# A change to a kernel

A Trainium2 kernel in raw Bass. Each change is traced through the code before it is run; then its result is given, and at the end why.

## The inputs

From the reference program:

~~~python
kernel_name = 'mk_xattn_ffn_d2_seqx_r4_04dcb5'
~~~

The reference program's inputs, by name, type and shape:

~~~text
x: float32 [1, 2048, 256]
ctx_768: float32 [1, 1601, 192]
L0_xattn_Wq: float32 [256, 512]
L0_xattn_Wk: float32 [192, 512]
L0_xattn_Wv: float32 [192, 512]
L0_xattn_Wo: float32 [512, 256]
L0_xattn_bo: float32 [256]
L0_ffn_W_exp: float32 [256, 1024]
L0_ffn_b_exp: float32 [1024]
L0_ffn_up_weights: float32 [10, 512, 2, 2]
L0_ffn_up_bias: float32 [1024]
L0_ffn_down_weights: float32 [10, 512, 2, 2]
L0_ffn_W_con: float32 [1024, 256]
L0_ffn_b_con: float32 [256]
L0_ffn_down_bias: float32 [256]
L1_xattn_Wq: float32 [256, 512]
L1_xattn_Wk: float32 [192, 512]
L1_xattn_Wv: float32 [192, 512]
L1_xattn_Wout: float32 [512, 256]
L1_xattn_bout: float32 [256]
L1_ffn_wqkv: float32 [2, 256, 1536]
L1_ffn_q_scale: float32 [2, 64]
L1_ffn_k_scale: float32 [2, 64]
L1_ffn_wo: float32 [2, 512, 256]
L1_ffn_ln_g: float32 [2, 256]
L1_ffn_ln_b: float32 [2, 256]
L1_ffn_w1: float32 [2, 256, 1364]
L1_ffn_b1: float32 [2, 1364]
L1_ffn_w2: float32 [2, 682, 256]
L1_ffn_b2: float32 [2, 256]
~~~

## The kernel

This version passes the check below. Parts that the changes do not touch are left out, as marked.

~~~python
import numpy as np
import concourse.bass as bass
from concourse import mybir
from contextlib import ExitStack
F32 = mybir.dt.float32
F32R = mybir.dt.float32r
BF16 = mybir.dt.bfloat16
ALU = mybir.AluOpType
ACT = mybir.ActivationFunctionType
AX = mybir.AxisListType
P = 128
NQ = 2048
D = 256
DT = D // P
NC_ = 1601
DC = 192
HEADS, DH = 8, 64
INNER = HEADS * DH
PAIRS = HEADS // 2
CH = 512
NCH = NQ // CH
KT = -(-NC_ // P)
LASTK = NC_ - (KT - 1) * P
EPS = 1e-5
HID0 = 4 * D
HT0 = HID0 // P
# ... lines 27 to 32 left out
NEG = -1e30
def key_rows(t):
    return P if t < KT - 1 else LASTK
# ... lines 36 to 47 left out
    def sb(self, name, shape, dt=F32):
        return self.stack.enter_context(self.nc.sbuf_tensor(f"{self.tag}_{name}", shape, dt))
    def ps(self, name, shape, dt=F32):
        return self.stack.enter_context(self.nc.psum_tensor(f"{self.tag}_{name}", shape, dt))
    def sem(self, name):
        self.sems.append(self.nc.alloc_semaphore(f"{self.tag}_{name}"))
        return self.sems[-1]
    def block(self):
        return self.stack.enter_context(self.nc.Block())
class Norm:
    def __init__(self, s, src, dst, ones_mean, eps, banks, source_ready=None):
        self.src, self.dst, self.ones_mean, self.eps, self.banks = src, dst, ones_mean, eps, banks
# ... lines 60 to 97 left out
    def square(self, act, c):
# ... lines 99 to 101 left out
        act.activation(self.sq[:, c % 2, :, :], self.dst[:, :, self.chunk(c)], ACT.Square).then_inc(self.squared, 1)
    def root(self, act, c):
# ... lines 104 to 106 left out
        act.activation(self.std[:, c % 2, :], self.var_ps[:, c % self.banks, :], ACT.Sqrt,
                       bias=self.eps[:, 0:1]).then_inc(self.std_done, 1)
# ... lines 109 to 113 left out
    def scale_all(self, pool):
        for c in range(NCH):
            pool.wait_ge(self.rstd_done, c + 1)
            pool.wait_ge(self.squared, c + 1)
            part = self.dst[:, :, self.chunk(c)]
            pool.tensor_tensor(part, part, self.rstd[:, c % 2:c % 2 + 1, :].broadcast_to([P, DT, CH]),
                               ALU.mult).then_inc(self.normed, 1)
def norm_phase(nc, tag, src, dst, ones_mean, eps):
    with Scope(nc, tag) as s:
        norm = Norm(s, src, dst, ones_mean, eps, 2)
        block = s.block()
        @block.tensor
        def _(pe):
            norm.mean(pe, 0)
            for c in range(1, NCH):
                norm.mean(pe, c)
                norm.variance(pe, c - 1)
            norm.variance(pe, NCH - 1)
        @block.scalar
        def _(act):
            for c in range(NCH):
                norm.square(act, c)
                norm.root(act, c)
        @block.vector
        def _(dve):
            norm.centre(dve, 0)
            for c in range(1, NCH):
                norm.centre(dve, c)
                norm.invert(dve, c - 1)
            norm.invert(dve, NCH - 1)
# ... lines 144 to 160 stand in the diff
        for g in range(TX // 4):
# ... lines 162 to 168 stand in the diff
            c, rest = divmod(n - lag, DT)
            return c if rest == 0 and 0 <= c < NCH else None
        block = s.block()
        @block.sync
# ... lines 173 to 178 stand in the diff
            pool.memset(ones_mean[:, :], 1.0 / D).then_inc(consts, 1)
            pool.memset(ones64[:, :], 1.0).then_inc(consts, 1)
            pool.memset(eps[:, :], EPS).then_inc(consts, 1)
            pool.wait_ge(ident_zero, 1)
            pool.affine_select(out=ident[:, :], in_=ident[:, :], compare_op=ALU.not_equal, fill=1.0,
                               base=0, pattern=[[-1, P]], channel_multiplier=1).then_inc(consts, 1)
            norm.scale_all(pool)
        @block.tensor
        def _(pe):
            pe.wait_ge(consts, 4)
            for n, (src, k, rows, tiles) in enumerate(groups):
# ... lines 190 to 196 stand in the diff
                    a = xin[:, t, k * P:k * P + rows] if src == "x" else cin[0:toks, t, k * P:k * P + rows]
                    last = pe.transpose(tp[0:rows, n % 4, j, 0:toks], a, ident[0:toks, 0:toks])
                last.then_inc(turned, 1)
                if due(n, 3) is not None:
                    norm.mean(pe, due(n, 3))
                if due(n, 5) is not None:
# ... lines 203 to 210 stand in the diff
        @block.vector
        def _(dve):
            for n, (src, k, rows, tiles) in enumerate(groups):
                dve.wait_ge(turned, n + 1)
                t0, toks = tiles[0][0] * P, sum(m for _, m in tiles)
                dst = resid if src == "x" else ctx_t
                dve.tensor_copy(dst[0:rows, k, t0:t0 + toks],
                                tp[0:rows, n % 4, :, :].rearrange("p j q -> p (j q)")[:, 0:toks]).then_inc(taken, 1)
                if due(n, 3) is not None:
                    norm.centre(dve, due(n, 3))
                if due(n, 6) is not None:
                    norm.invert(dve, due(n, 6))
KCOLS = [(0, CH), (CH, CH), (2 * CH, CH), (3 * CH, NC_ - 3 * CH)]
MCOLS = [(0, 400), (400, 400), (800, 400), (1199, 402)]
KEYW = NC_ + 1
# ... lines 226 to 231 stand in the diff
AHEAD = 3
MIDWAY = .5
KD_STEPS = (2, 2, 2, 1)
# ... lines 235 to 238 left out
def attention_order():
    units = lambda p, u: [("project", p, u, 0), ("split", p, u, 0)]
    query = lambda g: units(g // NCH, 4 + g % NCH) if g < CHUNKS else []
    maxima = lambda g: [("max", g, qt, j) for j in range(4) for qt in range(4)]
    def group(g):
        p, u = divmod(g - 1, NCH)
        keys = units(p + 1, u) if p + 1 < PAIRS else []
        m = maxima(g)
        out = m[:2] + keys[:1] + m[2:3] + keys[1:]
        if keys:
            out += [("half", p + 1, u, 0)] + m[3:4] + [("low", p + 1, u, 0)]
        else:
            out += m[3:4]
        q = query(g + 1)
        return out + m[4:12] + q[:1] + m[12:13] + q[1:] + m[13:] + [("gather", g, 0, 0)]
    def spread(few, many):
        out, left = [], list(few)
        for n, op in enumerate(many):
            while left and len(few) - len(left) <= n * len(few) / len(many):
# ... lines 258 to 271 stand in the diff
        stream += m[:1] + [("turn", g - 1, 0, 0)] * (g > 1) + m[1:]
        ends.append(len(stream))
    stream.append(("turn", CHUNKS - 1, 0, 0))
    ends.append(len(stream))
    sent = 0
    def fill(tiles):
        nonlocal sent
        g = int(tiles + AHEAD) // KT
        lo, hi = ([0] + ends + [ends[-1]])[min(g, len(ends)):][:2]
        while sent < lo + (hi - lo) * (tiles + AHEAD - g * KT) / KT and sent < len(stream):
# ... lines 282 to 286 left out
    for n in range(STEPS + 2):
        g, t = divmod(n, KT)
# ... lines 289 to 291 left out
        if t in VALUES_AFTER and (g or t > 1):
# ... lines 293 to 295 left out
            if valued % KT == 0:
                out.append(("evacuate", valued // KT - 1, 0, 0))
            fill(n + 1)
        if g and g < CHUNKS:
            if t == SUMS_AFTER:
                out.append(("sums", g - 1, 0, 0))
            if t in INVERT_AT:
                out.append(("invert", g - 1, INVERT_AT.index(t), 0))
            if t == DIVIDE_AT:
# ... lines 305 to 313 stand in the diff
        kd_hi = [s.sb(f"kd_hi{b}", [P, KEYW], F32R) for b in range(2)]
        kd_lo = [s.sb(f"kd_lo{b}", [P, KEYW], F32R) for b in range(2)]
        k_back = s.sb("k_back", [P, 2, CH])
        kd = s.sb("kd", [P, CH])
        v = s.sb("v", [P, KT, INNER])
        probs = s.sb("probs", [P, PBUFS, 2, CH])
        psum_p = s.sb("psum_p", [P, 2, 2, CH])
        av_sb = s.sb("av_sb", [P, 2, CH])
        s_sb = s.sb("s_sb", [P, 2, CH])
        o_sb = s.sb("o_sb", [P, 2, CH])
        shift = s.sb("shift", [P, 2, CH], F32R)
        ones_r = s.sb("ones_r", [P, P], F32R)
        mx = s.sb("mx", [P, 2, 8, 4])
        top = s.sb("top", [P, 2, 8])
        negmax_t = s.sb("negmax_t", [8, 2, P], F32R)
# ... lines 329 to 335 stand in the diff
        cast, k_copied, kd_made, kd_halved, kd_done = s.sem("cast"), s.sem("k_copied"), s.sem("kd_made"), s.sem("kd_halved"), s.sem("kd_done")
        topped, turned, shift_in = s.sem("topped"), s.sem("turned"), s.sem("shift_in")
        scored, exped, weighed, summed = s.sem("scored"), s.sem("exped"), s.sem("weighed"), s.sem("summed")
# ... lines 339 to 345 stand in the diff
        order = attention_order()
        units = {op[1:]: n for n, op in enumerate(op for op in order if op[0] == "project")}
        k_units = {op[1:]: n for n, op in enumerate(op for op in order if op[0] == "half")}
        slots, slot_reads, reads, kd_steps = {}, [], 0, 0
        reads_at, kd_at = {}, {}
        for op in order:
            if op[0] == "project":
                slots[op] = len(slot_reads)
                slot_reads.append(None)
            if op[0] == "split":
                here = slots[("project",) + op[1:]]
# ... lines 357 to 360 left out
                else:
                    reads += 1
                    slot_reads[here] = (ring_read, reads)
                    reads_at[("project",) + op[1:]] = reads
# ... lines 365 to 367 left out
            if op[0] in ("max", "turn"):
# ... lines 369 to 373 left out
        def adds_through(n):
            return n // KT * (KT - 1) + max(n % KT, 1)
        def k_block(u):
# ... lines 377 to 386 stand in the diff
                    sp.wait_ge(ring_read, reads_at[op])
                    for h in range(2):
                        sp.dma_start(shift[h * DH:h * DH + 1, g % 2, :].bitcast(F32).rearrange("a (t q) -> a t q", q=P),
                                     negmax_t[4 * h:4 * h + 4, g % 2, :].bitcast(F32)).then_inc(shift_in, 16)
                if kind == "divide":
                    p, c = divmod(g, NCH)
                    sp.wait_ge(outed, g + 1)
                    sp.dma_start(o_dram[p * P:(p + 1) * P, c * CH:(c + 1) * CH], o_sb[:, g % 2, :]).then_inc(o_stored[g % 2], 16)
            for i in range(2):
                sp.wait_ge(o_stored[i], 16 * CHUNKS // 2)
        @block.gpsimd
        def _(pool):
            pool.memset(shift[:, :, :].bitcast(F32), 0.0).then_inc(consts_set, 1)
            pool.memset(ones_r[:, :].bitcast(F32), 1.0).then_inc(consts_set, 1)
            for kind, n, _, _ in order:
                if kind == "scores":
                    g, t = divmod(n, KT)
                    if t == 0:
                        continue
                    rows = key_rows(t)
                    pool.wait_ge(exped, n + 1)
                    if t == 1:
                        if g >= 2:
                            pool.wait_ge(ring_full, slots[("sums", g - 2, 0, 0)] + 1)
                        a = probs[:, (n - 1) % PBUFS, :, :]
                    else:
                        pool.wait_ge(summed, adds_through(n) - 1)
# ... lines 414 to 423 stand in the diff
                    r = slots[op]
                    act.wait_ge(ring_full, r + 1)
                    if u < 4:
                        m = KCOLS[u][1]
                        if u < 3:
                            if (p, u) != (0, 0):
                                act.wait_ge(kd_made, kd_at[(p, u, 0)] - 2)
                            act.activation(k_back[:, u % 2, :], ring[:, r % RINGS, :], ACT.Copy).then_inc(k_copied, 1)
                        act.activation(k_hi[p % 2][:, k_block(u)], ring[:, r % RINGS, 0:m], ACT.Copy).then_inc(cast, 1)
                    else:
                        g = p * NCH + u - 4
                        act.activation(q_hi[g % QBUFS][:, :], ring[:, r % RINGS, :], ACT.Copy).then_inc(cast, 1)
                if kind == "half":
                    m = KCOLS[u][1]
# ... lines 438 to 446 stand in the diff
                    act.wait_ge(scored, n + 1)
                    if n >= PBUFS:
                        act.wait_ge(weighed, n - PBUFS + 1)
                        act.wait_ge(summed, adds_through(n - PBUFS))
                    act.activation(probs[0:rows, n % PBUFS, :, :], st[0:rows, n % 2, :, :], ACT.Exp,
                                   scale=DH ** -0.5).then_inc(exped, 1)
                if kind == "evacuate":
                    g = p
                    act.wait_ge(weighed, (g + 1) * KT)
                    if g >= 2:
                        act.wait_ge(outed, g - 1)
                    act.activation(av_sb[:, g % 2, :], av[:, :], ACT.Copy).then_inc(av_copied, 1)
                if kind == "sums":
                    g, r = p, slots[op]
                    act.wait_ge(ring_full, r + 1)
                    if g >= 2:
                        act.wait_ge(outed, g - 1)
                    act.activation(s_sb[:, g % 2, :], ring[:, r % RINGS, :], ACT.Copy).then_inc(sums_copied, 1)
        @block.vector
        def _(dve):
            for op in order:
                kind, p, u, t = op
                if kind == "split":
                    r = slots[("project", p, u, 0)]
                    bank = ring[:, r % RINGS, :]
                    dve.wait_ge(cast, units[(p, u, 0)] + 1)
                    if u < 4:
                        m = KCOLS[u][1]
                        first = min(m, BACK2)
                        if k_units[(p, u, 0)]:
                            dve.wait_ge(kd_done, k_units[(p, u, 0)])
                        if u == 0:
                            dve.tensor_copy(kd[:, 0:first], bank[:, 0:first]).then_inc(kd_made, 1)
# ... lines 480 to 483 left out
                        if m > first:
                            dve.wait_ge(k_copied, 3 * p + u + 1)
                            dve.tensor_tensor(kd[:, first:m], bank[:, first:m], k_back[:, u % 2, 0:m - first],
# ... lines 487 to 491 left out
                if kind == "low":
                    m = KCOLS[u][1]
# ... lines 494 to 496 left out
                if kind == "max":
# ... lines 498 to 500 left out
                    for h in range(2):
                        dve.wait_ge(ring_full, r + h + 1)
                        dve.reduce_max(mx[:, g % 2, 4 * h + u, t:t + 1], ring[:, (r + h) % RINGS, 0:MCOLS[t][1]],
                                       AX.X).then_inc(ring_read, 1)
                if kind == "gather":
                    g = p
                    dve.wait_ge(ring_read, reads_at[("max", g, 3, 3)])
                    if g >= 2:
                        dve.wait_ge(ring_full, slots[("turn", g - 2, 0, 0)] + 1)
                    dve.reduce_max(top[:, g % 2, :], mx[:, g % 2, :, :], AX.X).then_inc(topped, 1)
                if kind == "turn":
                    g, r = p, slots[op]
                    dve.wait_ge(ring_full, r + 1)
                    if g >= 2:
                        dve.wait_ge(shift_in, 32 * (g - 1))
                    dve.tensor_scalar(negmax_t[:, g % 2, :], ring[0:8, r % RINGS, 0:P], -1.0, None,
                                      ALU.mult).then_inc(ring_read, 1)
                if kind == "invert":
                    g, i = p, u
# ... lines 520 to 532 stand in the diff
            in_place = 0
            def ring_free(r):
                if r >= RINGS:
                    pe.wait_ge(*slot_reads[r - RINGS])
            for op in order:
# ... lines 538 to 567 stand in the diff
                    needed = max(units[(pair, n, 0)] + 1 for n in [4 + c] + list(range(min(t, 3) + 1)))
                    if needed > in_place:
                        in_place = needed
                        pe.wait_ge(cast, needed)
                    c0, m = MCOLS[t]
                    for h in range(2):
                        ring_free(r + h)
                        pe.matmul(ring[:, (r + h) % RINGS, 0:m], q_hi[g % QBUFS][halves[h], u * P:(u + 1) * P],
                                  k_hi[pair % 2][halves[h], c0:c0 + m], start=True, stop=True).then_inc(ring_full, 1)
                if kind == "turn":
                    ring_free(r)
                    pe.wait_ge(topped, p + 1)
                    pe.transpose(ring[0:8, r % RINGS, 0:P], top[:, p % 2, :], ident[:, :]).then_inc(ring_full, 1)
                if kind == "scores":
                    n = p
                    g, kt = divmod(n, KT)
                    pair = g // NCH
                    b = pair % 2
                    rows, keys = key_rows(kt), slice(kt * P, kt * P + key_rows(kt))
                    if n == 0:
                        pe.wait_ge(v_copied, KT)
                    if kt == 0:
                        pe.wait_ge(ring_read, reads_at[("project", pair, 4 + g % NCH, 0)])
# ... lines 591 to 595 left out
                    for i, (a, x) in enumerate(terms):
                        for h in range(2):
                            last = pe.matmul(st[0:rows, n % 2, h, :], a[halves[h], keys], x[halves[h], :],
# ... lines 599 to 606 left out
                if kind == "values":
                    n = p
                    g, kt = divmod(n, KT)
                    rows, pair = key_rows(kt), g // NCH
                    pe.wait_ge(exped, n + 1)
                    if kt == 0 and g:
                        pe.wait_ge(av_copied, g)
                    for h in range(2):
                        cols = slice((2 * pair + h) * DH, (2 * pair + h + 1) * DH)
# ... lines 616 to 618 left out
                if kind == "sums":
                    ring_free(r)
                    pe.wait_ge(summed, (p + 1) * (KT - 1))
# ... lines 622 to 624 left out
                    last.then_inc(ring_full, 1)
class Output:
    def __init__(self, s, o_dram, wo, bo, resid, banks):
        self.o_dram, self.wo, self.bo, self.resid, self.banks = o_dram, wo, bo, resid, banks
# ... lines 629 to 632 left out
        self.w_in = s.sem("o_w_in")
# ... lines 634 to 637 left out
    def load_chunk(self, sp, c):
        if c == 0:
            sp.dma_start(self.w[:, :, :], self.wo.rearrange("(k p) d -> p k d", p=P)).then_inc(self.w_in, 16)
        sp.dma_start(self.o[:, :, c * CH:(c + 1) * CH],
                     self.o_dram[:, c * CH:(c + 1) * CH].rearrange("(k p) q -> p k q", p=P)).then_inc(self.o_in[c], 16)
        if c == 0:
            sp.dma_start(self.bias[:, :], self.bo.rearrange("(k p) -> p k", p=P), allow_slow_non_contiguous=True).then_inc(self.bias_in, 16)
    def product(self, pe, i):
        n, k = divmod(i, PAIRS)
        c, m = divmod(n, DT)
        if i == 0:
            pe.wait_ge(self.w_in, 16)
# ... lines 650 to 653 left out
        last = pe.matmul(self.ps[:, n % self.banks, :], self.w[:, k, m * P:(m + 1) * P], self.o[:, k, c * CH:(c + 1) * CH],
                         start=k == 0, stop=k == PAIRS - 1)
        if k == PAIRS - 1:
            last.then_inc(self.made, 1)
    def add(self, dve, n):
# ... lines 659 to 662 left out
        part = self.resid[:, m, c * CH:(c + 1) * CH]
# ... lines 664 to 670 left out
        block = s.block()
        @block.sync
        def _(sp):
            for c in range(NCH):
                out.load_chunk(sp, c)
            constants.load(sp)
        @block.tensor
        def _(pe):
            per_chunk = DT * PAIRS
            for c in range(NCH + 1):
                for i in range(per_chunk):
                    if c < NCH:
                        out.product(pe, c * per_chunk + i)
                    if c and i == PAIRS:
                        norm.mean(pe, c - 1)
                if c:
                    norm.variance(pe, c - 1)
        @block.scalar
        def _(act):
            for c in range(NCH):
                norm.square(act, c)
                norm.root(act, c)
        @block.vector
        def _(dve):
            for c in range(NCH + 1):
                for m in range(DT):
                    if c < NCH:
                        out.add(dve, DT * c + m)
                    if m == 0 and c:
                        norm.centre(dve, c - 1)
                if c:
                    norm.invert(dve, c - 1)
            constants.convert_sel(dve)
        @block.gpsimd
        def _(pool):
            constants.convert_masks(pool)
            norm.scale_all(pool)
# ... lines 708 to 713 left out
def butterfly_phase(nc, a, ident, w_up, b_up, w_down, b_out, *attended):
    up_w, down_w = a["L0_ffn_up_weights"], a["L0_ffn_down_weights"]
    WD = D + 1
    ROWS = WITHIN * HT0
    with Scope(nc, "fold") as s:
# ... lines 719 to 722 left out
        rows = s.sb("rows", [ROWS, 2, P // 2, 4])
# ... lines 724 to 730 left out
        ring = s.ps("ring", [P, 4, CH])
# ... lines 732 to 734 left out
        ring_full, ring_read, kept, combined = s.sem("ring_full"), s.sem("ring_read"), s.sem("kept"), s.sem("combined")
# ... lines 736 to 739 left out
        block = s.block()
# ... lines 741 to 747 left out
        AHEAD = 16
# ... lines 749 to 771 left out
        def _(sp):
            slow = dict(allow_slow_non_contiguous=True)
            out.load_chunk(sp, 0)
            for d, w in enumerate((up_w, down_w)):
                sp.dma_start(rows[:, d, :, :], w[0:WITHIN].rearrange("s (t k) i j -> (s t) k (i j)", t=HT0)).then_inc(rows_in, 16)
            sp.dma_start(x[1][0][:, :, :], a["L0_ffn_W_con"].rearrange("(t p) d -> p t d", p=P)).then_inc(con_in, 16)
            for d, w in ((1, down_w), (0, up_w)):
                sp.dma_start(big[:, d, :, :], w[WITHIN:].rearrange("s (k p) i j -> (s k) p (i j)", p=P).rearrange("n p e -> p n e"),
                             **slow).then_inc(big_in, 16)
            sp.dma_start(exp[:, :, :], a["L0_ffn_W_exp"].rearrange("(k p) h -> p k h", p=P)).then_inc(exp_in, 16)
            sp.dma_start(pick[:, :, :], a["c_pick"]).then_inc(const_in, 16)
            out.load_chunk(sp, 1)
            sp.dma_start(perm[:, :, :], a["c_perm"]).then_inc(const_in, 16)
            sp.dma_start(x[0][1][:, :, D:WD], a["L0_ffn_b_exp"].rearrange("(t p a) -> p t a", p=P, a=1), **slow).then_inc(bias_in, 16)
            sp.dma_start(upb[:, :], a["L0_ffn_up_bias"].rearrange("(t p) -> p t", p=P), **slow).then_inc(bias_in, 16)
            for i, n in enumerate(("L0_ffn_b_con", "L0_ffn_down_bias")):
                sp.dma_start(biases[:, :, i], a[n].rearrange("(t p) -> p t", p=P), **slow).then_inc(bias_in, 16)
            for c in range(2, NCH):
                out.load_chunk(sp, c)
        @block.tensor
        def _(pe):
# ... lines 793 to 795 left out
            for n in range(IN):
# ... lines 797 to 799 left out
                last.then_inc(ring_full, 1)
# ... lines 801 to 812 left out
            done = AHEAD
            for n, item in enumerate(within):
# ... lines 815 to 825 left out
                src, _ = source(item)
                wd = WD if d == 0 else D
                pe.matmul(ring[:, r % 4, 0:wd], perm[:, st, :], src[:, t, :], start=True, stop=True).then_inc(ring_full, 1)
                for i in range(done, pieces_after(n)):
                    out.product(pe, i)
                done = pieces_after(n)
            for i in range(done, PIECES):
                out.product(pe, i)
            for n in range(IN):
                k, half = divmod(n, 2)
                pe.wait_ge(combined, len(items) if half else len(items) - 4)
# ... lines 837 to 841 left out
        def _(act):
            for m, item in enumerate(items):
                kind, d, st, t = item
                if m >= 4:
                    act.wait_ge(combined, m - 3)
                if m == 0:
                    act.wait_ge(con_in, 16)
                    act.wait_ge(big_in, 32)
                if kind == "within" and m == FIRST:
                    act.wait_ge(factor_done, 1)
                if done_before(item):
                    act.wait_ge(combined, done_before(item))
                elif d == 0:
                    act.wait_ge(ring_read, IN)
                    act.wait_ge(bias_in, 64)
                src, _ = source(item)
                wd = WD if d == 0 else D
                act.activation(tmp[:, m % 4, 0:wd], src[:, t, :], ACT.Copy, scale=factors(item)[0]).then_inc(kept, 1)
        @block.vector
        def _(dve):
            def combine(m, item):
                kind, d, st, t = item
                src, dst = source(item)
                wd = WD if d == 0 else D
                dve.wait_ge(kept, m + 1)
                if kind == "within":
                    n = m - FIRST
                    dve.wait_ge(ring_full, IN + n + 1)
# ... lines 870 to 878 left out
                dve.scalar_tensor_tensor(dst[:, t, :], partner, factors(item)[1], tmp[:, m % 4, 0:wd],
                                         ALU.mult, ALU.add).then_inc(combined, 1)
# ... lines 881 to 892 left out
            for m, item in enumerate(items):
                if m == 8:
                    for n in range(IN):
                        dve.wait_ge(ring_full, n + 1)
                        dve.tensor_copy(x[0][1][:, 2 * n:2 * n + 2, 0:D], ring[:, n, :].rearrange("p (t d) -> p t d", t=2)).then_inc(ring_read, 1)
                if m == 12:
                    dve.wait_ge(turned_done, 1)
                    for i in range(4):
                        dve.tensor_copy(sides[:, :, i, :], turned_w[:, i, :].rearrange("p (s t) -> p s t", t=HT0)).then_inc(sides_done, 1)
# ... lines 902 to 917 left out
            dve.tensor_tensor(b_up[:, :], x[0][0][:, :, D], upb[:, :], ALU.add)
            dve.tensor_tensor(b_out[:, :], biases[:, :, 0], biases[:, :, 1], ALU.add)
            for n in range(IN):
# ... lines 921 to 927 stand in the diff
        up_w = parts("up_w", [P, DT, HID0])
        down_w = parts("down_w", [P, HT0, D])
        x = parts("x", [P, 2, DT, CH])
        g = parts("g", [P, 2, HT0, CH])
# ... lines 932 to 934 left out
        made = s.sem("made")
        gelued = s.sem("gelued")
        out_done = s.sem("out_done")
# ... lines 938 to 946 stand in the diff
                pe.wait_ge(x_split, c + 1)
                for j in range(HT0):
                    if j == 2 and c >= 2:
                        norm.mean(pe, c - 2)
                    n = c * HT0 + j
                    if n >= 4:
                        pe.wait_ge(gelued, n - 3)
                    if c == 0 and j % 4 == 0:
                        pe.wait_ge(w_split, j // 4 + 1)
                    products = [(k, term) for k in range(DT) for term in TERMS]
                    for i, (k, (a, b)) in enumerate(products):
# ... lines 958 to 960 left out
            def down(c):
                for m in range(DT):
# ... lines 963 to 967 left out
                    if n == 0:
                        pe.wait_ge(w_split, 4)
                    products = [(j, term) for j in range(HT0) for term in TERMS]
                    for i, (j, (a, b)) in enumerate(products):
                        if m == 0 and i % len(TERMS) == 0:
                            pe.wait_ge(g_split, c * HT0 + j + 1)
# ... lines 974 to 985 left out
        def _(act):
            for n in range(NCH * HT0):
                c, j = divmod(n, HT0)
                act.wait_ge(made, n + 1)
                if n >= STAGED:
                    act.wait_ge(g_split, n - STAGED + 1)
                act.activation(gel[:, n % STAGED, :], hid[:, n % 4, :], ACT.Gelu, bias=b_up[:, j:j + 1]).then_inc(gelued, 1)
                if c >= 2 and j == HT0 // 2:
                    norm.square(act, c - 2)
                if c >= 2 and j == HT0 - 1:
                    norm.root(act, c - 2)
            for c in range(NCH - 2, NCH):
                norm.square(act, c)
                norm.root(act, c)
        @block.vector
        def _(dve):
            count = 0
            def split(dst, at, src, done):
                nonlocal count
                count += 1
                dve.tensor_copy(dst[0][at], src).then_inc(leading, 1)
                dve.wait_ge(leading, count)
                dve.tensor_tensor(dst[1][at], src, dst[0][at].bitcast(F32), ALU.subtract).then_inc(done, 1)
            def split_x(c):
                if c >= 2:
                    dve.wait_ge(made, (c - 1) * HT0)
                split(x, (slice(None), c % 2), hn[:, :, c * CH:(c + 1) * CH], x_split)
            def add(n):
                c, m = divmod(n, DT)
                dve.wait_ge(out_done, n + 1)
                part = resid[:, m, c * CH:(c + 1) * CH]
                dve.scalar_tensor_tensor(part, ps[:, m, :], b_out[:, m:m + 1], part, ALU.add, ALU.add).then_inc(added, 1)
            split_x(0)
            for i in range(2):
                half = (slice(None), slice(None), slice(i * CH, (i + 1) * CH))
                split(up_w, half, w_up[half], w_split)
            for c in range(NCH + 1):
                if c + 1 < NCH:
                    split_x(c + 1)
                for j in range(HT0):
# ... lines 1026 to 1031 left out
                    if c == 0 and j in (3, 6):
                        half = (slice(None), slice(j // 6 * HT0 // 2, (j // 6 + 1) * HT0 // 2))
# ... lines 1034 to 1044 left out
        def _(pool):
            norm.scale_all(pool)
# ... lines 1047 to 1049 left out
HALF = DH // 2
GROUP = 32
# ... lines 1052 to 1063 left out
def layer_phase(nc, tag, a, l, wqkv, y, y_mid, cst, ident, ones_mean, eps):
    with Scope(nc, tag) as s:
# ... lines 1066 to 1092 left out
        hn = s.sb("hn", [P, DT, CH])
# ... lines 1094 to 1098 left out
        ring = banks[:, 0:2, :]
# ... lines 1100 to 1102 left out
        sem = s.sem
        w_in, v_zero, table_in = sem("w_in"), sem("v_zero"), sem("table_in")
        ring_full, n2_full, st_full, tp_full, av_done = sem("ring_full"), sem("n2_full"), sem("st_full"), sem("tp_full"), sem("av_done")
        n2_part = sem("n2_part")
        raw_copied, squared, v_copied, norm_done = sem("raw_copied"), sem("squared"), sem("v_copied"), sem("norm_done")
        exped, pt_copied, o_copied = sem("exped"), sem("pt_copied"), sem("o_copied")
        clipped, rnormed, sin_done, qk_done = sem("clipped"), sem("rnormed"), sem("sin_done"), sem("qk_done")
        maxed, negged, inverted, p_normed, mid_done = sem("maxed"), sem("negged"), sem("inverted"), sem("p_normed"), sem("mid_done")
# ... lines 1111 to 1116 left out
        block = s.block()
        def st(u):
            at = 2 if u % 2 == 0 else 0
# ... lines 1120 to 1125 left out
        def ring_free(pe, c, pos):
            if pos < 2:
                if isinstance(c, int) and c == 0:
                    return
                pe.wait_ge(mid_done, DT * c + pos - 1)
            else:
                kind, n = RING_USES[pos - 2]
                sem, count = {"P": (squared, UNITS), "V": (v_copied, WPC), "B": (qk_done, UNITS)}[kind]
                pe.wait_ge(sem, count * c + n + 1)
# ... lines 1135 to 1147 left out
        def _(sp):
# ... lines 1149 to 1169 left out
            for c in range(NCH):
# ... lines 1171 to 1173 left out
                for j in range(UNITS):
# ... lines 1175 to 1177 left out
                    for r in range(0, P, HALF):
                        src = r + HALF if r % DH == 0 else r - HALF
# ... lines 1180 to 1185 left out
        def _(pe):
            def project(c, j):
# ... lines 1188 to 1214 left out
            def scores(c, u):
                w, m = divmod(u, PAIRS)
                first = isinstance(c, int) and c == 0
# ... lines 1218 to 1232 left out
            def turn(c, u):
# ... lines 1234 to 1330 left out
        def _(act):
# ... lines 1332 to 1338 left out
            def body(f, b):
# ... lines 1340 to 1364 left out
                for kind, n in MIDDLE:
# ... lines 1366 to 1371 left out
                    if kind == "E" and b is not None:
                        rows = hid_rows(n)
# ... lines 1374 to 1377 left out
                if f is not None:
                    first = isinstance(f, int) and f == 0
# ... lines 1380 to 1404 left out
        def _(dve):
# ... lines 1406 to 1410 left out
            def body(f, b):
# ... lines 1412 to 1433 left out
                    dve.scalar_tensor_tensor(inv_parts[:, :], inv_head[:, :].bitcast(F32), cst["low"][:, 0:1], norm,
                                             ALU.mult, ALU.add).then_inc(inv_split, 1)
# ... lines 1436 to 1462 left out
                if f is not None:
# ... lines 1464 to 1478 left out
                    for m in range(DT):
                        dve.wait_ge(ring_full, RING * f + RING_USES.index(("O", m)) + 1)
# ... lines 1481 to 1486 left out
            dve.wait_ge(w_in, 16 * NLOADS)
            iterations(dve, body)
        @block.gpsimd
        def _(pool):
            def body(f, b):
                if f is None:
                    return
                first = isinstance(f, int) and f == 0
# ... lines 1495 to 1499 left out
                for j in range(UNITS):
# ... lines 1501 to 1504 left out
                    pool.tensor_tensor(t_cos[:, j % 2, :], raw[:, j, :], table[:, 2 * i, :], ALU.mult).then_inc(cos_done, 1)
# ... lines 1506 to 1512 left out
def tables():
    t = np.arange(NQ, dtype=np.float32)
    half = np.arange(0, DH, 2, dtype=np.float32)
# ... lines 1516 to 1524 left out
    first = np.where((i < j) | (j < 0), NEG, 0.0).astype(np.float32)
# ... lines 1526 to 1530 left out
        for first in (0, GROUP // 2):
# ... lines 1532 to 1534 left out
    low = -(p % GROUP >= GROUP // 2).astype(np.float32).reshape(P, 1)
# ... lines 1536 to 1541 left out
class Constants:
# ... lines 1543 to 1547 left out
    def load(self, sp):
        sp.dma_start(self.sel_t[:, :, :], self.a["c_sel_t"]).then_inc(self.sel_in, 16)
        sp.dma_start(self.cst["low"][:, :], self.a["c_low"]).then_inc(self.loaded, 16)
# ... lines 1551 to 1554 left out
    def convert_masks(self, pool):
        pool.memset(self.y[:, :, 0:1], 0.0).then_inc(self.converted, 1)
        pool.memset(self.y_mid[:, :, 0:1], 0.0).then_inc(self.converted, 1)
        pool.tensor_copy(self.cst["ident_b"][:, :], self.cst["ident"][:, :]).then_inc(self.converted, 1)
# ... lines 1559 to 1577 left out
def store_phase(nc, a, b, ident, out):
    TX = NQ // P
    with Scope(nc, "store") as s:
# ... lines 1581 to 1587 left out
        block = s.block()
        @block.gpsimd
        def _(pool):
            for c in range(NCH):
                part = slice(c * CH, (c + 1) * CH)
                pool.tensor_tensor(y[:, :, part], a[:, :, part], b[:, :, part], ALU.add).then_inc(summed, 1)
        @block.tensor
        def _(pe):
            for n in range(TX // 2):
                pe.wait_ge(summed, n // 2 + 1)
                for j in range(2):
                    for k in range(DT):
                        t = 2 * n + j
                        last = pe.transpose(tp[:, n, j, k, :], y[:, k, t * P:(t + 1) * P], ident[:, :])
                last.then_inc(turned, 1)
        @block.vector
        def _(dve):
            for n in range(TX // 2):
                dve.wait_ge(turned, n + 1)
                dve.tensor_copy(o[:, 2 * n:2 * n + 2, :].rearrange("p j d -> p (j d)"),
                                tp[:, n, :, :, :].rearrange("p j k q -> p (j k q)")).then_inc(copied, 1)
        @block.sync
        def _(sp):
            ov = out.rearrange("b (t p) d -> p (b t) d", p=P)
            for n in range(4):
                sp.wait_ge(copied, 2 * (n + 1))
                sp.dma_start(ov[:, 4 * n:4 * n + 4, :], o[:, 4 * n:4 * n + 4, :]).then_inc(stored, 16)
            sp.wait_ge(stored, 64)
def transformer_kernel(nc, a, out):
    with Scope(nc, "all") as s:
        ident = s.sb("ident", [P, P])
        ones_mean = s.sb("ones_mean", [P, P])
        ones64 = s.sb("ones64", [P, DH])
        eps = s.sb("eps", [P, 1])
        resid = s.sb("resid", [P, DT, NQ])
        o_dram = nc.dram_tensor("o_scratch", (INNER, NQ), F32, kind="Internal").ap()
# ... lines 1624 to 1640 stand in the diff
        "L0_ffn_W_exp", "L0_ffn_b_exp", "L0_ffn_up_weights", "L0_ffn_up_bias", "L0_ffn_down_weights",
        "L0_ffn_W_con", "L0_ffn_b_con", "L0_ffn_down_bias",
        "L1_xattn_Wq", "L1_xattn_Wk", "L1_xattn_Wv", "L1_xattn_Wout", "L1_xattn_bout",
        "L1_ffn_wqkv", "L1_ffn_q_scale", "L1_ffn_k_scale", "L1_ffn_wo", "L1_ffn_ln_g", "L1_ffn_ln_b",
# ... lines 1645 to 1660 left out
~~~

## The check

Each version is built for the chip and then run in the instruction-level simulator with its race detector on. The run must end, and the outputs must be finite and agree with the reference within bounds. A version can fail by a data race, a semaphore race, a deadlock, NaN or inf, wrong values, a read of memory that it has not written, or a refusal by the build. The simulator fills memory that was never written with NaN and refuses most reads of bytes that still belong to an earlier tile.

## Change 1, to the kernel above

~~~diff
--- before.py
+++ after.py
@@ -144,17 +144,25 @@
         @block.gpsimd
         def _(pool):
             norm.scale_all(pool)
-def load_phase(nc, x, ctx, ident, ones_mean, ones64, eps, resid, ctx_t, hn):
+def load_attention_weights(eng, done, w, wv_sb, wq, wk, wv):
+    for dst, src in ((w[:, :, 0, :], wk), (wv_sb, wv)):
+        eng.dma_start(dst[:, 0, :], src[0:P, :]).then_inc(done, 16)
+        for h in range(2):
+            eng.dma_start(dst[h * DH:(h + 1) * DH, 1, :], src[P:DC, :]).then_inc(done, 16)
+    eng.dma_start(w[:, :, 1, :], wq.rearrange("(k p) n -> p k n", p=P)).then_inc(done, 16)
+    eng.wait_ge(done, 16 * 7)
+def load_phase(nc, x, ctx, ident, ones_mean, ones64, eps, resid, ctx_t, hn, *weights):
     xv = x.rearrange("b (t p) d -> p (b t) d", p=P)
     TX = NQ // P
     with Scope(nc, "load") as s:
         xin = s.sb("xin", [P, TX, D])
-        cin = s.sb("cin", [P, KT, DC])
+        cin = s.sb("cin", [P, KT, 2 * P])
         tp = s.ps("tp", [P, 4, 4, P])
         consts = s.sem("consts")
         ident_zero = s.sem("ident_zero")
         x_in = [s.sem(f"x_in{i}") for i in range(4)]
         c_in = s.sem("c_in")
+        w_in = s.sem("w_in")
         turned = s.sem("turned")
         taken = s.sem("taken")
         groups = []
@@ -162,7 +170,7 @@
             for k in range(DT):
                 groups.append(("x", k, P, [(4 * g + j, P) for j in range(4)]))
         for g in range(-(-KT // 4)):
-            for k, rows in ((0, P), (1, DC - P)):
+            for k, rows in ((0, P), (1, P)):
                 groups.append(("c", k, rows, [(t, key_rows(t)) for t in range(4 * g, min(4 * g + 4, KT))]))
         norm = Norm(s, resid, hn, ones_mean, eps, 2, (taken, lambda c: DT * (c + 1)))
         def due(n, lag):
@@ -173,6 +181,7 @@
         def _(sp):
             for i in range(4):
                 sp.dma_start(xin[:, 4 * i:4 * i + 4, :], xv[:, 4 * i:4 * i + 4, :]).then_inc(x_in[i], 16)
+            load_attention_weights(sp, w_in, *weights)
         @block.gpsimd
         def _(pool):
             pool.memset(ident[:, :], 0.0).then_inc(ident_zero, 1)
@@ -190,7 +199,7 @@
                 if src == "x":
                     pe.wait_ge(x_in[tiles[0][0] // 4], 16)
                 else:
-                    pe.wait_ge(c_in, 32)
+                    pe.wait_ge(c_in, 64)
                 if n >= 4:
                     pe.wait_ge(taken, n - 3)
                 for j, (t, toks) in enumerate(tiles):
@@ -203,8 +212,9 @@
                     norm.variance(pe, due(n, 5))
         @block.scalar
         def _(act):
-            act.dma_start(cin[:, 0:KT - 1, :], ctx[0, 0:(KT - 1) * P, :].rearrange("(t p) d -> p t d", p=P)).then_inc(c_in, 16)
-            act.dma_start(cin[0:LASTK, KT - 1, :], ctx[0, (KT - 1) * P:NC_, :]).then_inc(c_in, 16)
+            for at, dims in ((slice(0, DC), slice(0, DC)), (slice(DC, 2 * P), slice(P, DC))):
+                act.dma_start(cin[:, 0:KT - 1, at], ctx[0, 0:(KT - 1) * P, dims].rearrange("(t p) d -> p t d", p=P)).then_inc(c_in, 16)
+                act.dma_start(cin[0:LASTK, KT - 1, at], ctx[0, (KT - 1) * P:NC_, dims]).then_inc(c_in, 16)
             for c in range(NCH):
                 norm.square(act, c)
                 norm.root(act, c)
@@ -226,6 +236,7 @@
 BACK2 = 2 * P
 CHUNKS = PAIRS * NCH
 STEPS = CHUNKS * KT
+VPAIRS = -(-KT // 2)
 RINGS = 3
 QBUFS = 3
 PBUFS = 6
@@ -258,14 +269,14 @@
                 out.append(left.pop(0))
             out.append(op)
         return out + left
-    first = []
-    for op in [units(0, 4)] + [units(0, u) for u in range(4)]:
-        first += op
-        if op[0][2] < 4:
-            first += [("half", 0, op[0][2], 0), ("low", 0, op[0][2], 0)]
-    v_tiles = [("context", 0, t, 0) for t in range(KT)]
-    out = first + spread(v_tiles[:9] + query(1), maxima(0)) + [("gather", 0, 0, 0), v_tiles[9], ("turn", 0, 0, 0)]
-    out += v_tiles[10:]
+    first = units(0, 4)
+    for u in (0, 2):
+        first += [("project", 0, u, 0), ("project", 0, u + 1, 0)]
+        for i in (u, u + 1):
+            first += [("split", 0, i, 0), ("half", 0, i, 0), ("low", 0, i, 0)]
+    v_pairs = [("context", 0, n, 0) for n in range(VPAIRS)]
+    out = first + spread(v_pairs[:5] + query(1), maxima(0)) + [("gather", 0, 0, 0), v_pairs[5], ("turn", 0, 0, 0)]
+    out += v_pairs[6:]
     stream, ends = [], []
     for g in range(1, CHUNKS):
         m = group(g)
@@ -305,9 +316,8 @@
                 out.append(("divide", g - 1, 0, 0))
     g = CHUNKS - 1
     return out + [("sums", g, 0, 0)] + [("invert", g, i, 0) for i in range(4)] + [("divide", g, 0, 0)]
-def attention_phase(nc, tag, hn, ctx_t, wq, wk, wv, o_dram, ident, ones64):
+def attention_phase(nc, tag, hn, ctx_t, w, wv, o_dram, ident, ones64):
     with Scope(nc, tag) as s:
-        w = s.sb("w", [P, 2, 2, INNER])
         q_hi = [s.sb(f"q_hi{b}", [P, CH], F32R) for b in range(QBUFS)]
         q_lo = [s.sb(f"q_lo{b}", [P, CH], F32R) for b in range(QBUFS)]
         k_hi = [s.sb(f"k_hi{b}", [P, KEYW], F32R) for b in range(2)]
@@ -329,7 +339,6 @@
         st = s.ps("st", [P, 2, 2, CH])
         av = s.ps("av", [P, CH])
         ring = s.ps("ring", [P, RINGS, CH])
-        w_in, wv_in = s.sem("w_in"), s.sem("wv_in")
         consts_set = s.sem("consts_set")
         v_made, v_copied = s.sem("v_made"), s.sem("v_copied")
         ring_full, ring_read, sums_copied = s.sem("ring_full"), s.sem("ring_read"), s.sem("sums_copied")
@@ -339,7 +348,6 @@
         av_copied = s.sem("av_copied")
         inverted, outed = s.sem("inverted"), s.sem("outed")
         o_stored = [s.sem(f"o_stored{i}") for i in range(2)]
-        wv_sb = psum_p[:, 0, :, :]
         v_bank = lambda t: st[:, (t // 2) % 2, t % 2, :]
         halves = [slice(h * DH, (h + 1) * DH) for h in range(2)]
         block = s.block()
@@ -377,10 +385,6 @@
             return slice(KCOLS[u][0], sum(KCOLS[u]))
         @block.sync
         def _(sp):
-            for part in range(2):
-                weights = (wk, wq)[part]
-                for k, rows in enumerate((P, DC - P) if part == 0 else (P, P)):
-                    sp.dma_start(w[0:rows, k, part, :], weights[k * P:k * P + rows, :]).then_inc(w_in, 16)
             for op in order:
                 kind, g, _, _ = op
                 if kind == "turn":
@@ -414,10 +418,15 @@
                         a = psum_p[:, g % 2, :, :]
                     pool.tensor_tensor(psum_p[0:rows, g % 2, :, :], probs[0:rows, n % PBUFS, :, :], a[0:rows],
                                        ALU.add).then_inc(summed, 1)
+                if kind == "divide":
+                    g = n
+                    pool.wait_ge(inverted, 4 * (g + 1))
+                    pool.wait_ge(av_copied, g + 1)
+                    if g >= 2:
+                        pool.wait_ge(o_stored[g % 2], 16 * (g // 2))
+                    pool.tensor_tensor(o_sb[:, g % 2, :], av_sb[:, g % 2, :], s_sb[:, g % 2, :], ALU.mult).then_inc(outed, 1)
         @block.scalar
         def _(act):
-            act.dma_start(wv_sb[:, 0, :], wv[0:P, :]).then_inc(wv_in, 16)
-            act.dma_start(wv_sb[0:DC - P, 1, :], wv[P:DC, :]).then_inc(wv_in, 16)
             for op in order:
                 kind, p, u, _ = op
                 if kind == "project":
@@ -438,9 +447,10 @@
                     act.wait_ge(kd_made, kd_at[op[1:]])
                     act.activation(kd_hi[p % 2][:, k_block(u)], kd[:, 0:m], ACT.Copy).then_inc(kd_halved, 1)
                 if kind == "context":
-                    rows = key_rows(u)
-                    act.wait_ge(v_made, u + 1)
-                    act.activation(v[0:rows, u, :], v_bank(u)[0:rows], ACT.Copy).then_inc(v_copied, 1)
+                    for n in range(2 * u, min(2 * u + 2, KT)):
+                        rows = key_rows(n)
+                        act.wait_ge(v_made, n + 1)
+                        act.activation(v[0:rows, n, :], v_bank(n)[0:rows], ACT.Copy).then_inc(v_copied, 1)
                 if kind == "scores":
                     n = p
                     rows = key_rows(n % KT)
@@ -520,13 +530,6 @@
                     dve.wait_ge(sums_copied, g + 1)
                     part = s_sb[:, g % 2, i * P:(i + 1) * P]
                     dve.reciprocal(part, part).then_inc(inverted, 1)
-                if kind == "divide":
-                    g = p
-                    dve.wait_ge(inverted, 4 * (g + 1))
-                    dve.wait_ge(av_copied, g + 1)
-                    if g >= 2:
-                        dve.wait_ge(o_stored[g % 2], 16 * (g // 2))
-                    dve.tensor_tensor(o_sb[:, g % 2, :], av_sb[:, g % 2, :], s_sb[:, g % 2, :], ALU.mult).then_inc(outed, 1)
         @block.tensor
         def _(pe):
             pe.wait_ge(consts_set, 2)
@@ -538,30 +541,33 @@
                 kind, p, u, t = op
                 r = slots.get(op)
                 if kind == "context":
-                    rows = key_rows(u)
-                    if u == 0:
-                        pe.wait_ge(wv_in, 32)
+                    tiles = range(2 * u, min(2 * u + 2, KT))
+                    if u >= 2:
+                        pe.wait_ge(v_copied, 2 * u - 2)
+                    for n in tiles:
+                        keys = slice(n * P, n * P + key_rows(n))
+                        pe.matmul(v_bank(n)[0:key_rows(n)], ctx_t[:, 0, keys], wv[:, 0, :], start=True, stop=False)
+                    for i, n in enumerate(tiles):
+                        keys = slice(n * P, n * P + key_rows(n))
+                        pe.matmul(v_bank(n)[0:key_rows(n)], ctx_t[halves[i], 1, keys], wv[halves[i], 1, :],
+                                  start=False, stop=True).then_inc(v_made, 1)
+                if kind == "project":
+                    cols = slice(p * P, (p + 1) * P)
                     if u >= 4:
-                        pe.wait_ge(v_copied, u - 3)
-                    pe.matmul(v_bank(u)[0:rows], ctx_t[:, 0, u * P:u * P + rows], wv_sb[:, 0, :], start=True, stop=False)
-                    pe.matmul(v_bank(u)[0:rows], ctx_t[0:DC - P, 1, u * P:u * P + rows], wv_sb[0:DC - P, 1, :],
-                              start=False, stop=True).then_inc(v_made, 1)
-                if kind == "project":
-                    if r == 0:
-                        pe.wait_ge(w_in, 64)
-                    ring_free(r)
-                    cols = slice(p * P, (p + 1) * P)
-                    if u < 4:
-                        c0, m = KCOLS[u]
-                        pe.matmul(ring[:, r % RINGS, 0:m], w[:, 0, 0, cols], ctx_t[:, 0, c0:c0 + m], start=True, stop=False)
-                        last = pe.matmul(ring[:, r % RINGS, 0:m], w[0:DC - P, 1, 0, cols], ctx_t[0:DC - P, 1, c0:c0 + m],
-                                         start=False, stop=True)
-                    else:
+                        ring_free(r)
                         c0 = (u - 4) * CH
                         for k in range(DT):
                             last = pe.matmul(ring[:, r % RINGS, :], w[:, k, 1, cols], hn[:, k, c0:c0 + CH],
                                              start=k == 0, stop=k == DT - 1)
-                    last.then_inc(ring_full, 1)
+                        last.then_inc(ring_full, 1)
+                    elif p or u % 2 == 0:
+                        blocks = [(i, r + i, *KCOLS[u + i]) for i in range(1 if p else 2)]
+                        for i, at, c0, m in blocks:
+                            ring_free(at)
+                            pe.matmul(ring[:, at % RINGS, 0:m], w[:, 0, 0, cols], ctx_t[:, 0, c0:c0 + m], start=True, stop=False)
+                        for i, at, c0, m in blocks:
+                            pe.matmul(ring[:, at % RINGS, 0:m], w[halves[i], 1, 0, cols], ctx_t[halves[i], 1, c0:c0 + m],
+                                      start=False, stop=True).then_inc(ring_full, 1)
                 if kind == "max":
                     g = p
                     pair, c = divmod(g, NCH)
@@ -921,7 +927,7 @@
                 k, half = divmod(n, 2)
                 dve.wait_ge(out_done, n + 1)
                 dve.tensor_copy(w_up[:, k, half * CH:(half + 1) * CH], ring[:, n, :])
-def butterfly_ffn_phase(nc, hn, w_up, b_up, w_down, b_out, resid, ones_mean, eps):
+def butterfly_ffn_phase(nc, hn, w_up, b_up, w_down, b_out, resid, ones_mean, eps, *next_weights):
     STAGED = 4
     with Scope(nc, "ffn0") as s:
         parts = lambda name, shape: [s.sb(f"{name}_{n}", shape, F32R) for n in ("hi", "lo")]
@@ -938,9 +944,14 @@
         added = s.sem("added")
         leading = s.sem("leading")
         w_split, x_split, g_split = s.sem("w_split"), s.sem("x_split"), s.sem("g_split")
+        next_in = s.sem("next_in")
         norm = Norm(s, resid, hn, ones_mean, eps, 1, (added, lambda c: DT * (c + 1)))
         block = s.block()
         TERMS = ((0, 0), (1, 0), (0, 1))
+        @block.sync
+        def _(sp):
+            sp.wait_ge(w_split, 4)
+            load_attention_weights(sp, next_in, *next_weights)
         @block.tensor
         def _(pe):
             def up(c):
@@ -1624,17 +1635,20 @@
         with Scope(nc, "ctx") as s1:
             ctx_t = s1.sb("ctx_t", [P, 2, NC_ + 1])
             hn = s1.sb("hn", [P, DT, NQ])
-            load_phase(nc, a["x"], a["ctx_768"], ident, ones_mean, ones64, eps, resid, ctx_t, hn)
-            attention_phase(nc, "att0", hn, ctx_t, a["L0_xattn_Wq"], a["L0_xattn_Wk"], a["L0_xattn_Wv"], o_dram, ident, ones64)
             with Scope(nc, "bf") as s2:
                 w_up = s2.sb("w_up", [P, DT, HID0])
                 w_down = s2.sb("w_down", [P, HT0, D])
                 b_up = s2.sb("b_up", [P, HT0])
                 b_out = s2.sb("b_out", [P, DT])
+                att_w = w_up[:, :, :].rearrange("p k (i n) -> p k i n", i=2)
+                att_wv = w_down[:, 0:HT0 // 2, :].rearrange("p (k i) d -> p k (i d)", k=2)
+                att_in = lambda l: [a[f"L{l}_xattn_W{n}"] for n in "qkv"]
+                load_phase(nc, a["x"], a["ctx_768"], ident, ones_mean, ones64, eps, resid, ctx_t, hn, att_w, att_wv, *att_in(0))
+                attention_phase(nc, "att0", hn, ctx_t, att_w, att_wv, o_dram, ident, ones64)
                 butterfly_phase(nc, a, ident, w_up, b_up, w_down, b_out, o_dram, a["L0_xattn_Wo"], a["L0_xattn_bo"], resid)
                 norm_phase(nc, "ln1", resid, hn, ones_mean, eps)
-                butterfly_ffn_phase(nc, hn, w_up, b_up, w_down, b_out, resid, ones_mean, eps)
-            attention_phase(nc, "att1", hn, ctx_t, a["L1_xattn_Wq"], a["L1_xattn_Wk"], a["L1_xattn_Wv"], o_dram, ident, ones64)
+                butterfly_ffn_phase(nc, hn, w_up, b_up, w_down, b_out, resid, ones_mean, eps, att_w, att_wv, *att_in(1))
+                attention_phase(nc, "att1", hn, ctx_t, att_w, att_wv, o_dram, ident, ones64)
         y = gated_layers(nc, s, a, o_dram, resid, ident, ones_mean, eps)
         store_phase(nc, resid, y, ident, out)
 _INS = ["x", "ctx_768", "L0_xattn_Wq", "L0_xattn_Wk", "L0_xattn_Wv", "L0_xattn_Wo", "L0_xattn_bo",
~~~

### Trace

1. The hunks, in order.
   - `load_attention_weights`: seven DMAs on one semaphore, then `wait_ge(done, 16 * 7)`.
   - `load_phase`: `cin` widens from 192 to 256 columns, the k=1 groups from 64 to 128 rows, and `w_in` is new. The sync engine loads weights. The PE waits `c_in` 64, fed by four context DMAs.
   - `attention_order`: `VPAIRS` is new, K projections come in pairs for pair 0, and V tiles come in pairs.
   - `attention_phase`: local `w`, the `wv_sb` alias, `w_in`, `wv_in` and their DMAs go. Divide moves from vector to gpsimd.
   - Act `context` copies two tiles. PE `context` and `project` use row halves.
   - `butterfly_ffn_phase`: a sync body reloads weights after `w_split` 4.
   - `transformer_kernel`: the weights live in views of `w_up` and `w_down`, and scope "bf" now spans both attentions.

2. Weight loader. Each of wk and wv gives 1 + 2 DMAs, and wq gives 1: 3 + 3 + 1 = 7, so 112 is the full total. No partial count is waited on. Destinations are disjoint: `dst[:, 0, :]`, then partitions 0:64 and 64:128 of `dst[:, 1, :]`, each from rows 128:192. Shapes: `w_up` [128,2,1024] becomes [128,2,2,512]. `w_down[:, 0:4, :]` is [128,4,256] and becomes [128,2,512] with i and d adjacent. Both match 512 columns of source.

3. Context load. `cin[..., 0:192]` gets dims 0:192 and `cin[..., 192:256]` gets dims 128:192. Columns 128:256 therefore hold dims 128..191 twice. Tile 12 has 65 tokens (1601 − 1536). The transpose reads `cin[0:toks, ...]`, so partitions 65 up are never read. Four DMAs at 16 give 64, matching the wait. The copy `dst[0:rows, k, ...]` with rows=128 fills all of `ctx_t[:, 1, 0:1601]`, duplicated in the upper half. Each `tp` bank still holds at most 4 × 128 fp32 = 2 KiB.

4. Does half 1 compute the right sum? `ctx_t[64:128, 1]` against `w[64:128, 1, 0]` is dims 128..191 against rows 128..191 of wk, the same product as half 0. Only one half is added per block, so nothing is counted twice.

5. PE context pairs. Pair u uses `v_bank(2u)` and `v_bank(2u+1)`, that is `st[:, u%2, 0]` and `st[:, u%2, 1]`, two separate banks. For u=2 the wait is `v_copied` 2 (tiles 0,1). For u=3 it is 4. For u=6 (tile 12 only) it is 10, which covers tiles 8,9 of pair 4. Exactly the banks' former tenants are drained. `v_made` rises in tile order. Act waits n+1 for each tile, 13 copies in all, and the first scores wait `v_copied` 13. The list slices [:5], [5], [6:] cover all 7 pairs.

6. Row tiles and banks. Is there a moment when two row tiles write one bank? The order is full(A), full(B), row 0 half(A), row 64 half(B). The two half matmuls, which may overlap in the array, target different banks. The full matmul uses all rows, and the Trainium skill's tensor-engine page states that MATMULs start and complete in program order. Its PSUM page reports the collision between different row tiles of one tiling mode, which here fall in separate banks. Each bank has its own `start=True`, so neither group clears the other's bits. Operand starts 0 and 64 agree between lhsT and rhs.

7. Ring slots. The query is slot 0, K blocks 0,1 are slots 1,2, and blocks 2,3 are slots 3,4. At `project (0,0)` the PE fills 1 and 2 with no wait (both below 3). At (0,1) it emits nothing, as `p or u % 2 == 0` is false. At (0,2) it waits for the readers of slots 0 and 1, the query split and split 0, both earlier in the order. `ring_full` rises in slot order. For p ≥ 1 there is one block in half 0, as before. Slots r and r+1 are consecutive because the two project ops are adjacent in `first`.

8. Act and DVE around the paired projections. Could act's project 1 wait on something behind it? It waits `kd_made` at `kd_at − 2`. With `KD_STEPS` (2,2,2,1), and the left-out lines taken to total them, that is 4 − 2 = 2. Split 0 supplies these once it has `cast` and `k_copied` 1 from project 0. Act then runs half 0, DVE low 0 raises `kd_done`, and split 1 proceeds. Project 2 waits 4, so split 1 has finished with `k_back[:, 0]` before it is overwritten. Project 3 writes no `k_back`. No cycle appears and no `k_back` buffer is lost early. Lines 480 to 483 and 365 to 367 are left out.

9. Divide on gpsimd. `av_sb`, `s_sb` and `o_sb` are all SBUF, so no PSUM rule is touched. The `continue` for t == 0 belongs only to scores. The waits move with it: `inverted` 4(g+1), `av_copied` g+1, and `o_stored` 16·(g//2). For g=2 that is 16, the store of g=0. A second store on that semaphore needs divide 2 first, so one DMA is in flight per semaphore. For g=15 it is 112, seven stores.

10. Do the producers still order the reuse? Act's `sums` and `evacuate` wait `outed` g−1, now raised by gpsimd after divide g−2. DVE's invert waits `sums_copied`, which follows that wait, so s_sb is free even without the DVE divide. Gpsimd at divide depends on invert, sums and evacuate, all earlier in the order. Its own preceding adds wait `exped` of earlier scores. Every wait points backwards, so a cycle cannot close.

11. Reload in ffn0. Is anything still reading `w_up` or `w_down`? `split` raises `w_split` on its second read, after waiting for the first through `leading`. The splits are two halves of `up_w`, then slices 0:4 (j=3) and 4:8 (j=6) of `w_down`. The count 4 therefore means all fp32 source reads have ended. The PE reads the split copies. `b_up` and `b_out` are separate tensors.

12. Attention reads the weights without its own wait. The loading sync body waits for 112 before its block ends, and attention starts in the next block. That ordering is by the block boundary, on which `ctx_t` and `hn` also rely. Butterfly rewrites `w_up` only after attention's block. `psum_p` no longer hosts wv.

13. Space in attention, bytes per partition: q 12288; k_hi, kd_hi, kd_lo six × 6408 = 38448; k_back and kd 6144; v 26624; probs 24576; psum_p 8192; av, s, o 12288; shift 4096; small ones 1856. That is 134512. Outer: resid, ctx_t, hn and constants 46868; bf 16424. The total is 197804 against about 212,800, about 15 KB spare. PSUM is 4 + 1 + 3 = 8 banks, unchanged.

14. Weighing. No fault was followed to a failure. The riskiest new access is the row 64 half matmul accumulating onto a bank opened by a full-height matmul; the pairing over two banks (`at % RINGS`, `v_bank(n)`) and in-order completion close it. Second is the ffn0 overwrite, closed by `sp.wait_ge(w_split, 4)`. The forecast is a pass, with some doubt left for the omitted lines around `kd_made`.

Verdict before the run: it passes the check (chance of passing: 86 in 100).

### Result

The version deadlocked.

~~~text
DeadlockException: Deadlock detected!
simulate(): machine quiescent with 53 timeline(s) still parked — deadlock:
  core 0 I-1083: parked on SemWait { wait: SyncWait { sync_type: semaphore, id: 101, ant_name: Some("att0_v_made"), wait_mode: sem_ge_imm, wait_value: Some(11), wait_reg: None }, receive_overhead_ns: 8 }
  core 0 I-2179: parked on SemWait { wait: SyncWait { sync_type: semaphore, id: 103, ant_name: Some("att0_ring_full"), wait_mode: sem_ge_imm, wait_value: Some(33), wait_reg: None }, receive_overhead_ns: 7 }
[cut]
~~~

## Trying a fix

The message, cut after two of 53 waits, shows `att0_v_made` at 11, act's `context` copy of tile 10, and `att0_ring_full` at 33, DVE's `max` on slot 32. The PE's own wait is not among the lines shown. In `attention_order`, the changed `spread(v_pairs[:5] + query(1), maxima(0))` spreads seven ops over 16 maxima. The query's `project` lands before maximum 12 and its `split` before maximum 14. Slots 0 to 4 are the first projections and 5 to 28 are maxima 0 to 11, so the query takes slot 29 and maximum 13 takes 32 and 33. With `RINGS` 3, `ring_free(32)` waits for the split's read of slot 29, while DVE must pass maximum 13 before that split. Act starves behind the PE. The former eleven ops left one maximum between. A repair must guarantee that spacing, as `group` does explicitly.

~~~diff
--- before.py
+++ after.py
@@ -276,5 +276,7 @@
             first += [("split", 0, i, 0), ("half", 0, i, 0), ("low", 0, i, 0)]
     v_pairs = [("context", 0, n, 0) for n in range(VPAIRS)]
-    out = first + spread(v_pairs[:5] + query(1), maxima(0)) + [("gather", 0, 0, 0), v_pairs[5], ("turn", 0, 0, 0)]
+    tops, q = maxima(0), query(1)
+    out = first + spread(v_pairs[:5], tops[:12]) + q[:1] + tops[12:13] + q[1:] + tops[13:]
+    out += [("gather", 0, 0, 0), v_pairs[5], ("turn", 0, 0, 0)]
     out += v_pairs[6:]
     stream, ends = [], []
~~~

The query keeps slot 29, maximum 12 takes 30 and 31, and the split now precedes maximum 13, so slot 32 waits only for an earlier read. Five V pairs fall before maxima 0, 3, 5, 8 and 10, still in tile order, and no operation is lost or counted twice. Later groups already keep one maximum between project and split. The remaining risk is a second fault that the early stop hid, in the divide on gpsimd or the reload in ffn0. Chance of passing: 88 in 100.

The patched version passed the check.

The pass confirms that `project` and `split` with one maximum between them end the deadlock; no chip ran it. This cures the fault. `spread` no longer places the query, and one V pair moves from before maximum 7 to before maximum 8. "A repair must guarantee that spacing" is too strict: with no maximum between, slot 32 would also come after the split. No other printed place needs mending; `group` keeps one maximum between.

## Why change 1 failed

The rule comes from the code: a ring slot's reader must stand in `order` before the PE demands the slot `RINGS` later, wherever the reading engine must first pass work that needs that later slot or one after it. Before the change, the longer list given to `spread` kept the query's two ops one maximum apart. A chip would hang too: the Trainium skill's page on debugging hangs names unsatisfiable semaphore waits as a usual cause (not run).

The trace in hindsight. Step 5 dismissed the new order with "The list slices [:5], [5], [6:] cover all 7 pairs". It checked that every pair appears and never ran `spread`. Step 7 followed the ring only through slots 0–4. Step 10 then asserted "Every wait points backwards, so a cycle cannot close". That is false: one of the PE's ring waits points forward to a split later in `order`.

The printed condition `len(few) - len(left) <= n * len(few) / len(many)` gives the placement by hand. Before the change, 9 + 2 = 11 items put the project before maximum 14 and the split before 15. Shrinking the list to 7 items widened the gap from one maximum to two, from two slots to four.

`group` prints a safe spacing, `q[:1] + m[12:13] + q[1:]`, which the patched version copies. The trace named no second fault, and the pass showed none.

To carry over. When a change alters the length of a list that a proportional interleaver spreads, recompute where each producer and its reader land. Where the reader's engine must pass work on the slots demanded between them before it reaches the read, check that these slots number fewer than `RINGS`.
